# A change to a kernel

A Trainium2 kernel in raw Bass. Each change is traced through the code before it is run; then its result is given, and at the end why.

## The inputs

From the reference program:

~~~python
kernel_name = 'mk_cond_seq_d2_seqx_r4_4821d2'
~~~

The reference program's inputs, by name, type and shape:

~~~text
x: float32 [8, 512, 256]
cond_256: float32 [8, 64]
L0_cond_norm_w: float32 [256, 64]
L0_cond_up_w: float32 [2048, 256]
L0_cond_down_w: float32 [256, 1024]
L1_cond_attn_gamma_w: float32 [256, 64]
L1_cond_attn_beta_w: float32 [256, 64]
L1_cond_W_q: float32 [256, 256]
L1_cond_W_k: float32 [256, 256]
L1_cond_W_v: float32 [256, 256]
L1_cond_W_o: float32 [256, 256]
L1_cond_attn_alpha_w: float32 [256, 64]
L1_cond_ffn_gamma_w: float32 [256, 64]
L1_cond_ffn_beta_w: float32 [256, 64]
L1_cond_gate_w: float32 [1024, 256]
L1_cond_hidden_w: float32 [1024, 256]
L1_cond_out_w: float32 [256, 1024]
L1_cond_out_b: float32 [256]
L1_cond_ffn_alpha_w: float32 [256, 64]
~~~

## The kernel

This version passes the check below. Parts that the changes do not touch are left out, as marked.

~~~python
import concourse.bass as bass
from concourse import mybir
from contextlib import ExitStack
def cond_seq_kernel(nc, x_tok, xT, condT, vec_wT, up_wT, down_wT, wqT, wkT, wvT, woT, gate_wT, hidden_wT,
                    out_wT, out_b, out):
    f32 = mybir.dt.float32
    f32r = mybir.dt.float32r
    bf16 = mybir.dt.bfloat16
    ALU = mybir.AluOpType
    ACT = mybir.ActivationFunctionType
    AX = mybir.AxisListType
    P = 128
    B = condT.shape[1]
    C = condT.shape[0]
    D = vec_wT.shape[2]
    KD = D // P
    S = xT.shape[0] * P // B
    T = S // P
    FF = down_wT.shape[0]
    KF = FF // P
    NH = gate_wT.shape[1] // P
    HD = 16
    G = 4
    J = 4
    GP = G // 2
# ... lines 26 to 30 left out
    ROWS = 3 * HD
    SROWS = ROWS + 2
    ctx = ExitStack()
    with ctx:
        def sb(stack, name, shape, dt=f32, side="left"):
            return stack.enter_context(nc.sbuf_tensor(name, shape, dt, side=side))
        def sem(name):
            return ctx.enter_context(nc.semaphore(name))
# ... lines 39 to 43 left out
        single = [ctx.enter_context(nc.psum_tensor(f"bank{i}", [P, W], f32)) for i in range(6)]
        raw_pair = ctx.enter_context(nc.psum_tensor("raw_pair", [P, 2, W], f32))
        psum = [s[:] for s in single] + [raw_pair[:, half, :] for half in range(2)]
# ... lines 47 to 51 left out
        gate_w = [sb(ctx, f"gate_w{i}", [P, KD, NH * P], f32r) for i in range(2)]
        hidden_w = [sb(ctx, f"hidden_w{i}", [P, KD, NH * P], f32r) for i in range(2)]
        out_w = [sb(ctx, f"out_w{i}", [P, NH, D], f32r) for i in range(2)]
# ... lines 55 to 57 left out
        wo = [sb(ctx, f"wo{i}", [P, GP, D], f32r) for i in range(2)]
        x_in = sb(ctx, "x_in", [P, T, KD, P])
        xa_part = [sb(ctx, f"xa_part{i}", [P, KD, S], f32r) for i in range(2)]
# ... lines 61 to 69 left out
        o_st = sb(staged, "o_st", [P, GP, D], side="right")
        staged.close()
        q_stack = sb(ctx, "q_stack", [P, 2 * G, S], f32r, side="right")
        k_stack = sb(ctx, "k_stack", [P, 2 * G, S], f32r, side="right")
        split = sb(ctx, "split", [P, 8, S], f32r, side="right")
# ... lines 75 to 82 left out
        out_st = up_st[:, 1, :].rearrange("p (k n) -> p k n", k=NH)
# ... lines 84 to 101 left out
        alpha_stored = sem("alpha_stored")
        down_steps = sem("down_steps")
        mean_summed = sem("mean_summed")
        late = [(q_st, wq, wqT), (k_st, wk, wkT), (v_st, wv, wvT), (o_st, wo, woT),
# ... lines 106 to 117 left out
        up_val_done = sem("up_val_done")
        gelu_done = sem("gelu_done")
        h_done = sem("h_done")
# ... lines 121 to 126 left out
        x1_done = sem("x1_done")
# ... lines 128 to 135 left out
        CREDIT1 = {x_split: 1, x_scaled: 2, gelu_done: 2, h_done: 2, quantised: 1, down_done: 2, x1_done: 4, ms_done: 1, rstd_done: 2, ms2_done: 1,
# ... lines 137 to 140 left out
        ones_ready = sem("ones_ready")
# ... lines 142 to 148 left out
        pair_free = [sem("bank_a_free"), sem("bank_b_free")]
# ... lines 150 to 163 left out
        score_full = sem("score_full")
        exp_done = sem("exp_done")
# ... lines 166 to 191 left out
        CREDIT2 = {pair_free[0]: 1, pair_free[1]: 1, raw_read: 1, exp_done: 1, pv_done: 2, o_read: 1, on_low: 1,
                   shift_loaded: 1, prod_low: 1, q_in_low: 1, f_in_low: 2,
                   x2_done[0]: 1, x2_done[1]: 1, y_done: 2, y_stored[0]: 1, y_stored[1]: 1}
        def credited(s, value):
            return value + CREDIT1.get(s, CREDIT2.get(s, 0))
# ... lines 197 to 221 left out
        gate_bank = psum[0:2]
        val_bank = psum[2:4]
        down_bank = psum[5]
        xn_bank = psum[4]
        UP, TURN, DOWN, NORM, STORE = 1, 3, 3, 4, 5
        STEPS = B * T + STORE
        def load_tile(sp, n):
# ... lines 229 to 237 left out
            if live(n, 0):
                if n > T:
                    sp.wait_ge(x1_done, credited(x1_done, n - T))
                sp.dma_start(xt[:, n % (T + 1), :], x_tok[n // T, n % T * P:(n % T + 1) * P, :]) \
                    .then_inc(xt_loaded[n % (T + 1)], 16)
        def act_tile(act, n):
            def act_gelu(j):
# ... lines 245 to 247 left out
                act.wait_ge(h_done, credited(h_done, 2 * m + j - 1))
                nc.scalar.activation(gelu[:, j, :], gate_bank[j][:], ACT.Gelu, scale=rstd[:, m % 2:m % 2 + 1]) \
                    .then_inc(gelu_done, 1)
            if live(n, NORM):
                m = n - NORM
                act.wait_ge(x1_done, credited(x1_done, m + 1))
# ... lines 254 to 290 left out
        def pool_tile(pool, n):
            if live(n, 0):
                if n >= 2:
                    pool.wait_ge(up_val_done, 2 * n - 2)
# ... lines 295 to 297 left out
                pool.wait_ge(gelu_done, credited(gelu_done, 2 * n - 2))
                pool.wait_ge(h_done, credited(h_done, 2 * n - 2))
# ... lines 300 to 308 left out
        def pe_tile(pe, n):
# ... lines 310 to 320 left out
            def up_gate(j):
                up(j, 0, gate_bank, FF, gelu_done, up_gate_done)
            def up_value(j):
                up(j, 1, val_bank, 0, h_done, up_val_done)
# ... lines 325 to 330 left out
            if live(n, DOWN):
# ... lines 332 to 335 left out
                pe.wait_ge(x1_done, credited(x1_done, m))
# ... lines 337 to 350 left out
        def dve_tile(dve, n):
            if live(n, 0):
                dve.wait_ge(x_scaled, credited(x_scaled, n + 1))
                if n >= 2:
                    dve.wait_ge(up_val_done, 2 * n - 2)
# ... lines 356 to 359 left out
            def gate(j):
                m = n - UP
                dve.wait_ge(up_val_done, 2 * m + j + 1)
                dve.wait_ge(gelu_done, credited(gelu_done, 2 * m + j + 1))
                nc.vector.scalar_tensor_tensor(h[:, j * W:(j + 1) * W], val_bank[j][:],
                                               rstd[:, m % 2:m % 2 + 1], gelu[:, j, :], ALU.mult, ALU.mult) \
                    .then_inc(h_done, 1)
# ... lines 367 to 373 left out
            if live(n, DOWN):
# ... lines 375 to 381 left out
                nc.vector.scalar_tensor_tensor(x1t[:, m % T, :], down_bank[:, 0:D], dequant[:, m % 2:m % 2 + 1],
                                               xt[:, m % (T + 1), :], ALU.mult, ALU.add).then_inc(x1_done, 1)
# ... lines 384 to 388 left out
            if live(n, UP):
                m = n - UP
                gate(1)
                dve.wait_ge(h_done, credited(h_done, 2 * m + 2))
# ... lines 393 to 422 left out
        def store_alphas_sp(sp):
            sp.wait_ge(alpha_done, 3)
            sp.dma_start(alpha_dram, alpha_sb[:].rearrange("b a n -> b (a n)")).then_inc(alpha_stored, 16)
        def load_late_sp(sp, numbers):
            for n in numbers:
# ... lines 428 to 431 left out
                wo_rows = woT.rearrange("(g e j d) n -> e j d g n", g=GP, e=2, j=J)
                for j in range(J):
                    for e in range(2):
                        row = 32 * j + HD * e
                        sp.dma_start(o_st[row:row + HD, :, :], wo_rows[e, j]).then_inc(weight_loaded[n], 16)
# ... lines 437 to 485 left out
        def vector_pe(v, k):
            return nc.tensor.matmul(psum[7][:, (v * KD + k) * B:(v * KD + k + 1) * B],
# ... lines 488 to 493 left out
        def vectors_pe(pe):
# ... lines 495 to 500 left out
            for v in range(2):
                last = nc.tensor.matmul(psum[6][0:B, v * D:(v + 1) * D], cond_sb[:], vec_w[:, 5 + v, :],
                                        start=True, stop=True)
            last.then_inc(vectors_done, 1)
        def mean_pe(pe):
            pe.wait_ge(consts_ready, 4)
            pe.wait_ge(down_steps, 1)
            nc.tensor.matmul(psum[5][:, 0:1], ones[:], absum[:], start=True, stop=True).then_inc(mean_summed, 1)
        def vectors_view():
            return psum[7][:, 0:5 * KD * B].rearrange("p (v b) -> p b v", b=B)
# ... lines 511 to 518 left out
        def alphas_dve(dve):
            dve.wait_ge(vectors_done, 3)
            dve.wait_ge(small_loaded, 16 * 2)
            nc.vector.tensor_copy(alpha_sb[:, 0:2, :], psum[6][0:B, :].rearrange("b (a n) -> b a n", a=2)) \
# ... lines 523 to 535 left out
        def down_mean_dve(dve):
            dve.wait_ge(mean_summed, 1)
            nc.vector.tensor_scalar(mean[:], psum[5][:, 0:1], 1.0 / (FF * D), 1e-5, ALU.mult, ALU.max) \
# ... lines 539 to 552 left out
        def phase1_program(eng, tile_step, before):
            for n in range(STEPS):
                before(eng, n)
                tile_step(eng, n)
        PIECES = [(n, part) for n in range(7) for part in range((1, 1, 1, 1, 4, 4, 4)[n])]
        def pieces_at(n):
            return [i for i in range(len(PIECES)) if n == (3 + i if i < 2 else 5 + (i - 2) // 2)]
# ... lines 560 to 566 stand in the diff
        def before_sp(sp, n):
            if n == 1:
                load_up_sp(sp)
            elif n == 2:
                load_down_sp(sp)
                load_late_sp(sp, (0, 1, 2, 3))
            elif n == 3:
                sp.wait_ge(up_low, len(CHUNKS))
                load_late_sp(sp, (4, 5))
            elif n == T + 2:
                sp.wait_ge(down_steps, 6)
                load_late_sp(sp, (6,))
            elif n == 2 * T:
                store_alphas_sp(sp)
            elif n == XA_AT:
                for s in range(2):
                    sp.wait_ge(xa_stored[s], credited(xa_stored[s], 2 * 16))
                load_xa_sp(sp, 0)
            elif n == XA_NEXT_AT:
                for s in range(2):
# ... lines 587 to 592 stand in the diff
                    sp.wait_ge(pair_free[w], credited(pair_free[w], 1))
                    stack_dma(sp, 0, w, half, r)
        def before_act(act, n):
            if n == 0:
                load_small_act(act)
            elif n == 1:
                for i in range(len(CHUNKS)):
                    up_high_act(act, i)
            for i in pieces_at(n):
                late_high_act(act, i)
            if n == SPLIT_AT:
                split_xa_act(act, 0)
            for w in range(2):
                if n == QK_AT[w] + 1:
# ... lines 607 to 614 stand in the diff
        def before_pool(pool, n):
            if n == 0:
                constants_pool(pool)
            for i in pieces_at(n - 1):
                late_low_pool(pool, i)
# ... lines 620 to 625 stand in the diff
        def before_pe(pe, n):
            if n == 0:
                scale_pe(pe)
            elif n == 4:
                vectors_pe(pe)
            for w in range(2):
                if n == QK_AT[w]:
                    pe.wait_ge(par_ready, 2)
                    pe.wait_ge(alpha_done, 3)
                    qk_pe(pe, 0, 0, w, 0, psum[6 + w])
                if n == HALF_AT:
# ... lines 637 to 652 stand in the diff
            elif n == 1:
                for i in range(len(CHUNKS)):
                    up_low_dve(dve, i)
            elif n == STORE:
                vectors_dve(dve)
                alphas_dve(dve)
            for w in range(2):
# ... lines 660 to 675 stand in the diff
        x1_in = sb(ctx, "x1_in", [P, T, D])
        xf_part = [sb(ctx, f"xf_part{i}", [P, KD, S], f32r) for i in range(2)]
        x2 = sb(ctx, "x2", [P, T, D])
        o_sb = sb(ctx, "o_sb", [P, S])
        o_tok = sb(ctx, "o_tok", [P, S])
        o_pair = sb(ctx, "o_pair", [P, S])
        inv_sum = sb(ctx, "inv_sum", [P, S // 32, 1])
# ... lines 683 to 687 left out
        score_bank = psum[0:3]
        ab = psum[3:5]
        o_bank = psum[5]
        SOFTMAX_SCALE = HD ** -0.5
# ... lines 692 to 694 left out
        HALVES = 2 * G * T
        SHIFTS = 8 * 16
        STACK = 12 * 16
        RESERVED = NH - 2
        def staging(m, w, early=False):
            if m == 0 or early:
                return split[:, 2 + w, :], split[:, 6 + w, :]
            return hid[0][:, RESERVED + w, :], hid[1][:, RESERVED + w, :]
        PROJECTION = [(a, m, k) for k in range(KD) for a, m in PARTS]
        def qk_pe(pe, c, m, w, use, bank=None):
            bank = ab[w] if bank is None else bank
            pe.wait_ge(q_in_low, credited(q_in_low, c + 1))
            pe.wait_ge(pair_free[w], credited(pair_free[w], use))
# ... lines 708 to 712 left out
        def qk_act(act, m, w, use, bank=None, early=False):
# ... lines 714 to 717 left out
        def qk_dve(dve, m, w, n, bank=None, early=False):
# ... lines 719 to 721 left out
            nc.vector.scalar_tensor_tensor(low, bank[:], SOFTMAX_SCALE if w == 0 else 1.0, high.bitcast(f32),
                                           ALU.mult, ALU.subtract).then_inc(pair_free[w], 1)
        def stack_dma(eng, m, w, half, r, early=False):
            part = ((0, 0, 1), (0, 1, 0))[w][r]
            eng.dma_start((q_stack, k_stack)[w][64 * half + r:64 * half + ROWS:ROWS // HD, G * m:G * m + G, :]
                          .bitcast(f32), staging(m, w, early)[part][64 * half:64 * half + 64, :].bitcast(f32)) \
                .then_inc(stacked[m], 16)
        def stack_sp(sp, m, uses, scores=None, all_rows=False, early=False):
            for w in range(2):
                sp.wait_ge(pair_free[w], credited(pair_free[w], uses[w] + 1))
                if scores is not None:
                    sp.wait_ge(score_full, scores)
                for r in range(ROWS // HD - (2 if w == 1 and not all_rows else 0)):
                    for half in range(2):
                        stack_dma(sp, m, w, half, r, early)
        def stack_act(act, m, half, use, scores=None):
            act.wait_ge(pair_free[1], credited(pair_free[1], use + 1))
            if scores is not None:
                act.wait_ge(score_full, scores)
            for r in range(ROWS // HD - 2, ROWS // HD):
                stack_dma(act, m, 1, half, r)
        def v_pe(pe, c, m, use):
            pe.wait_ge(q_in_low, credited(q_in_low, c + 1))
            pe.wait_ge(pair_free[m], credited(pair_free[m], use))
# ... lines 746 to 751 left out
        def v_act(act, c, m, use):
            act.wait_ge(pv_done, credited(pv_done, c * 16))
            act.wait_ge(pair_full[m], use + 1)
            nc.scalar.activation(v_ext[:, m * HALF:(m + 1) * HALF, :, 0:HD],
                                 ab[m][:].rearrange("p (t h d) -> p t h d", t=HALF, d=HD), ACT.Copy) \
                .then_inc(pair_free[m], 1)
# ... lines 758 to 801 left out
        def shift_dma(eng, g, part, i):
# ... lines 803 to 805 left out
            eng.dma_start(dst[:, :, :, i, :].bitcast(f32), shift_rows[first:first + J * T, :]) \
                .then_inc(shift_loaded, 16)
        def shift_sp(sp, b, g, blocks=P // 32):
            sp.wait_ge(shift_turned, b * G + (g + 1))
            for part in range(2):
                for i in range(blocks):
                    shift_dma(sp, g, part, i)
# ... lines 813 to 832 left out
        def values_pe(pe, b, g, kt, v_use=None):
            if v_use is not None:
                m = kt // HALF
                pe.wait_ge(pair_free[m], credited(pair_free[m], v_use[m] + 1))
# ... lines 837 to 839 left out
            for j in range(J):
                last = nc.tensor.matmul(o_bank[32 * j:32 * j + HD + 1, :], v_ext[:, kt, J * g + j, :],
# ... lines 842 to 847 left out
        def sums_dve(dve, b, g):
# ... lines 849 to 851 left out
            nc.vector.transpose(o_tok[:], o_bank[:]).then_inc(o_read, 1)
        def divide_dve(dve, b, g):
            blocks = o_tok[:].rearrange("p (q d) -> p q d", d=32)
            dve.wait_ge(o_read, credited(o_read, b * G + (g + 1)))
            nc.vector.reciprocal(inv_sum[:], blocks[:, :, HD:HD + 1]).then_inc(norm_steps, 1)
            dve.wait_ge(norm_steps, b * (2 * G) + (2 * g + 1))
            pairs = o_pair[:].rearrange("p (q e d) -> p q e d", e=2, d=HD)
            nc.vector.tensor_tensor(pairs[:, :, g % 2, :], blocks[:, :, 0:HD],
                                    inv_sum[:].broadcast_to([P, S // 32, HD]), ALU.mult).then_inc(norm_steps, 1)
        def turn_dve(dve, b, gp):
            dve.wait_ge(norm_steps, b * (2 * G) + (4 * gp + 4))
            dve.wait_ge(on_low, credited(on_low, b * GP + gp))
            nc.vector.transpose(o_sb[:], o_pair[:]).then_inc(on_done, 1)
        def normalise_act(act, b, gp, wo_use=None):
            act.wait_ge(on_done, b * GP + (gp + 1))
            if wo_use is not None:
                act.wait_ge(pair_free[1], credited(pair_free[1], wo_use + 1))
            nc.scalar.activation(split[:, gp, :], o_sb[:], ACT.Copy).then_inc(on_high, 1)
        def normalise_pool(pool, b, gp):
            pool.wait_ge(on_high, b * GP + (gp + 1))
# ... lines 872 to 879 left out
        def wo_pe(pe, c, t, use):
            m = t // HALF
            if t == 0:
                pe.wait_ge(on_low, credited(on_low, c * GP + GP))
            if t % HALF == 0:
                pe.wait_ge(pair_free[m], credited(pair_free[m], use))
            steps = [(a, wp, gp) for gp in range(GP) for a, wp in PARTS]
            for i, (a, wp, gp) in enumerate(steps):
                last = nc.tensor.matmul(ab[m][:, (t % HALF) * D:(t % HALF + 1) * D],
                                        split[:, 4 * a + gp, t * P:(t + 1) * P], wo[wp][:, gp, :],
# ... lines 890 to 892 left out
        def wo_dve(dve, c, m, use):
# ... lines 894 to 896 left out
            nc.vector.tensor_tensor(by_tiles(scratch[m]), bank_view(m),
                                    aalpha[:].unsqueeze(1).broadcast_to([P, HALF, D]), ALU.mult) \
                .then_inc(pair_free[m], 1)
        def x2_dve(dve, c, m, use, rows=None):
# ... lines 901 to 903 left out
            dve.wait_ge(pair_free[m], credited(pair_free[m], use + 1))
# ... lines 905 to 919 left out
        def scaled_wo_pool(pool, step):
            halves_of = [x_in[:, 2 * n:2 * n + 2, :, :].rearrange("p t k n -> p t (k n)") for n in range(2)]
            scale = aalpha[:].unsqueeze(1).broadcast_to([P, GP, D])
            if step < 2:
                pool.wait_ge(aalpha_loaded, B * 16)
                nc.gpsimd.tensor_tensor(halves_of[step], wo[step][:].bitcast(f32), scale, ALU.mult) \
                    .then_inc(alpha_product, 1)
            elif step == 2:
                pool.wait_ge(alpha_product, 2)
                nc.gpsimd.tensor_tensor(halves_of[0], halves_of[0], halves_of[1], ALU.add).then_inc(alpha_product, 1)
            else:
                pool.wait_ge(scaled_high, 1)
                nc.gpsimd.tensor_tensor(wo[1][:], halves_of[0], wo[0][:].bitcast(f32), ALU.subtract) \
                    .then_inc(scaled_low, 1)
        def scaled_wo_act(act):
            act.wait_ge(alpha_product, 3)
            nc.scalar.activation(wo[0][:], x_in[:, 0:2, :, :].rearrange("p t k n -> p t (k n)"), ACT.Copy) \
# ... lines 937 to 958 left out
        def xf_pe(pe, c, use, normed=None):
            pe.wait_ge(xn3_done, 2 * c + 2)
            for k in range(KD):
                pe.wait_ge(pair_free[k], credited(pair_free[k], use[k]))
# ... lines 963 to 968 left out
        def xf_dve(dve, c, use, splits):
# ... lines 970 to 972 left out
            nc.vector.tensor_scalar(x_in[:, :, 0, :], ab[0][:].rearrange("p (t n) -> p t n", t=T),
                                    affine[:, 0:1], affine[:, KD:KD + 1], ALU.mult, ALU.add).then_inc(pair_free[0], 1)
        def xf_act(act, c, use, splits):
# ... lines 976 to 982 left out
            nc.scalar.activation(x_in[:, :, 1, :], ab[1][:].rearrange("p (t n) -> p t n", t=T), ACT.Identity,
                                 bias=affine[:, KD + 1:KD + 2], scale=affine[:, 1:2]).then_inc(pair_free[1], 1)
        def xf_pool(pool, c, use, order):
            for k in order:
                pool.wait_ge(pair_free[k], credited(pair_free[k], use[k] + 1))
# ... lines 988 to 990 left out
        def work_bank(n, f, spare):
            return psum[n] if spare and f % 2 == 1 else ab[n]
        def hidden_pe(pe, c, n, f, use, spare=False):
            order = (0, 1) if spare else (1, 0)
            pe.wait_ge(f_in_high, KD * (c + 1))
            pe.wait_ge(pair_free[n], credited(pair_free[n], use + (max(f - 1, 0) if spare else f)))
# ... lines 997 to 1003 left out
        def gate_act(act, c, f, use, spare=False):
            act.wait_ge(pair_full[0], use + (f + 1))
            if f > 0:
                act.wait_ge(pair_free[1], credited(pair_free[1], use + f))
            nc.scalar.activation(scratch[0][:], work_bank(0, f, spare)[:], ACT.Tanh, scale=0.5).then_inc(tanh_done, 1)
        def gate_dve(dve, c, f, spare=False):
            dve.wait_ge(tanh_done, c * NH + (f + 1))
            nc.vector.scalar_tensor_tensor(scratch[0][:], scratch[0][:], 1.0, work_bank(0, f, spare)[:], ALU.add, ALU.mult) \
                .then_inc(pair_free[0], 1)
        def product_dve(dve, c, f, use, spare=False):
            dve.wait_ge(pair_free[0], credited(pair_free[0], use + (f + 1)))
            dve.wait_ge(prod_low, credited(prod_low, c * NH + f))
            dve.wait_ge(pair_full[1], use + (f + 1))
            nc.vector.scalar_tensor_tensor(scratch[1][:], scratch[0][:], 0.5, work_bank(1, f, spare)[:], ALU.mult, ALU.mult) \
                .then_inc(pair_free[1], 1)
        def product_act(act, c, f, use, staged):
            if f == RESERVED:
                act.wait_ge(stacked[1], staged * STACK)
            act.wait_ge(pair_free[1], credited(pair_free[1], use + (f + 1)))
            nc.scalar.activation(hid[0][:, f, :], scratch[1][:], ACT.Copy).then_inc(prod_high, 1)
        def product_pool(pool, c, f):
            pool.wait_ge(prod_high, c * NH + (f + 1))
            nc.gpsimd.tensor_tensor(hid[1][:, f, :], scratch[1][:], hid[0][:, f, :].bitcast(f32), ALU.subtract) \
                .then_inc(prod_low, 1)
        def out_pe(pe, c, t, half, use):
            m = t // HALF
            if half == 0 and t % HALF == 0:
                pe.wait_ge(pair_free[m], credited(pair_free[m], use))
            pe.wait_ge(prod_low, credited(prod_low, c * NH + NH // 2 * (half + 1)))
            steps = [(a, wp, f) for f in range(NH) for a, wp in PARTS]
            n = len(steps) // 2
            for i in range(half * n, half * n + n):
                a, wp, f = steps[i]
                last = nc.tensor.matmul(ab[m][:, (t % HALF) * D:(t % HALF + 1) * D], hid[a][:, f, t * P:(t + 1) * P],
# ... lines 1038 to 1040 left out
        def out_dve(dve, c, m, use):
            dve.wait_ge(fscale_loaded, (c + 1) * 16)
            dve.wait_ge(prod_low, credited(prod_low, c * NH + NH))
            dve.wait_ge(pair_full[m], use + 1)
            nc.vector.tensor_tensor(by_tiles(scratch[m]), bank_view(m),
                                    fscale[:].unsqueeze(1).broadcast_to([P, HALF, D]), ALU.mult).then_inc(pair_free[m], 1)
        def out_pool(pool, c, m, use):
            pool.wait_ge(x2_biased, c + 1)
            pool.wait_ge(pair_free[m], credited(pair_free[m], use + 1))
# ... lines 1050 to 1055 stand in the diff
            return {"xf": 6, "ffn": 8, "out": 24} if following else {"xf": 7, "ffn": 9, "out": 25}
        def plan(ffn, following):
            table = [[] for _ in range(HALVES)]
            if ffn:
# ... lines 1060 to 1070 stand in the diff
                at_h = stages(following)
                table[at_h["xf"]] = [("xf",)]
                for f in range(NH):
                    table[at_h["ffn"] + 2 * f] = [("gate", f)]
                    table[at_h["ffn"] + 2 * f + 1] = [("hidden", f)]
                for n, pieces in enumerate(OUT_PIECES if following else OUT_PIECES[:LAST_PIECES]):
                    table[at_h["out"] + n] = [("out", t, half) for t, half in pieces]
            return table
        def uses(ffn, following):
            order = ["qk1"] * ffn + ["v"] + ["wo"] * ffn + ["qk0"] * (following > 0) + ["xf"] * ffn
            at = {stage: (n, n) for n, stage in enumerate(order)}
            n = len(order)
            at["hidden"] = n
            at["out"] = n + NH
            return at, (n + NH + 1 if ffn else n)
# ... lines 1086 to 1093 stand in the diff
            for i in range(FILL):
                nc.tensor.matmul(ab[1][:], wo[0][:, i % GP, 0:P], wo[1][:, 0:2, :].rearrange("p g n -> p (g n)"),
                                 start=(i == 0), stop=(i == FILL - 1))
        def fill_last_pe(pe, h, u, at):
            if h == LAST_FILLS[0]:
                pe.wait_ge(pair_free[0], credited(pair_free[0], u + at["wo"][0] + 1))
            for i in range(LAST_FILL):
                nc.tensor.matmul(ab[0][:], wo[0][:, i % GP, 0:P], wo[1][:, 0:2, :].rearrange("p g n -> p (g n)"),
                                 start=(i == 0), stop=(i == LAST_FILL - 1))
        def fill_pe(pe, h, u, at, count):
            if h == FILL_FIRST:
                pe.wait_ge(pair_free[0], credited(pair_free[0], u + at["v"][0] + 1))
            if h == FILL_NEXT:
                pe.wait_ge(pair_free[0], credited(pair_free[0], u + at["qk0"][0] + 1))
            for i in range(count):
                nc.tensor.matmul(ab[0][:], wo[0][:, i % GP, 0:P], wo[1][:, 0:2, :].rearrange("p g n -> p (g n)"),
                                 start=(i == 0), stop=(i == count - 1))
        BEFORE = 2
# ... lines 1112 to 1114 left out
        def excursion_pe(pe, b, h, ffn, following):
            g, kt = h // 2 // T, h // 2 % T
            rb, rg, e = raw_at(b, h + AHEAD)
            raws = following or h + AHEAD < RAWS * G
            for x in range(2):
                score_pe(pe, b, g, kt, 2 * (h % 2) + x)
                if raws and ffn:
# ... lines 1122 to 1138 stand in the diff
                if not following and h in LAST_FILLS:
                    fill_last_pe(pe, h, u, at)
                for p in table[h]:
                    if p[0] == "qk":
                        qk_pe(pe, b if p[1] == 1 else b + 1, p[1], p[2], u + at[f"qk{p[1]}"][p[2]])
                    elif p[0] == "v":
                        v_pe(pe, b, p[1], u + at["v"][p[1]])
                    elif p[0] == "wo":
                        wo_pe(pe, b - 1, p[1], u + at["wo"][p[1] // HALF])
                    elif p[0] == "xf":
                        xf_pe(pe, b - 1, both(u, at["xf"]))
                    elif p[0] == "out":
# ... lines 1151 to 1159 stand in the diff
                    if p[0] == "gate":
                        gate_act(act, b - 1, p[1], u + at["hidden"])
                    elif p[0] == "qk" and p[1:] != (1, 0):
                        if not ffn and p[2] == 0:
                            act.wait_ge(stacked[1], STACK)
                        qk_act(act, p[1], p[2], u + at[f"qk{p[1]}"][p[2]])
                for x in range(2):
                    exp_act(act, b, g, kt, 2 * (h % 2) + x)
                for p in done:
                    if p[0] == "hidden":
                        product_act(act, b - 1, p[1], u + at["hidden"], b + 1)
                        if not following and p[1] == 3:
                            scaled_wo_act(act)
                if ffn and h == 0:
# ... lines 1174 to 1182 stand in the diff
                for m in range(2):
                    if ffn and h == WO_AT + 1 + m:
                        squares_act(act, b - 1, m)
                if ffn and h == WO_AT + 3:
                    normed_act(act, b - 1)
                if ffn and h == at_h["xf"]:
                    xf_act(act, b - 1, both(u, at["xf"]), b + 2 if following else b + 1)
                if not ffn and h % RAWS == RAWS - 3:
# ... lines 1191 to 1199 stand in the diff
                    if p in (("qk", 1, 1), ("qk", 0, 1)):
                        qk_dve(dve, p[1], 1, 4 * b + (2 if p[1] == 1 else 4))
                    elif p[0] == "wo" and p[1] % HALF == HALF - 1:
                        wo_dve(dve, b - 1, p[1] // HALF, u + at["wo"][p[1] // HALF])
                        if p[1] == T - 1:
                            x2_dve(dve, b - 1, 1, u + at["wo"][1])
                    elif p[0] == "hidden":
                        product_dve(dve, b - 1, p[1], u + at["hidden"])
                    elif p[0] == "out" and p[1] % HALF == HALF - 1 and p[2] == 1:
# ... lines 1209 to 1212 left out
                if h < HALVES and (following or h + AHEAD < RAWS * G):
# ... lines 1214 to 1220 left out
                if ffn and h == WO_AT + 1:
                    x2_dve(dve, b - 1, 0, u + at["wo"][0])
                if ffn and h == WO_AT + 3:
                    normed_dve(dve, b - 1)
                if ffn and h == at_h["xf"] + 1:
                    xf_dve(dve, b - 1, both(u, at["xf"]), b + 2 if following else b + 1)
                for p in done:
                    if p[0] == "gate":
                        gate_dve(dve, b - 1, p[1])
                    elif p == ("qk", 0, 0):
                        qk_dve(dve, 0, 0, 4 * b + 4)
                if h < HALVES and h % 8 == 0 and (g > 0 or ffn):
                    sums_dve(dve, *last_of(b, g))
                if h == 0 and ffn:
                    divide_dve(dve, *last_of(b, g))
                if ffn and h == 0:
                    qk_dve(dve, 1, 0, 4 * b + 2)
                if h == 0 and ffn:
                    turn_dve(dve, b - 1, GP - 1)
                if h % 8 == 1 and g > 0:
# ... lines 1241 to 1247 stand in the diff
                done = table[h - 1] if h > 0 else []
                if ffn and h == 1:
# ... lines 1250 to 1256 stand in the diff
                if ffn and h == at_h["xf"]:
                    xf_pool(pool, b - 1, both(u, at["xf"]), (1, 0))
                    bias_pool(pool, b - 1)
                for p in done:
                    if p[0] == "hidden":
                        product_pool(pool, b - 1, p[1])
                        if not following and p[1] < 4:
                            scaled_wo_pool(pool, p[1])
                    elif p[0] == "out" and p[1] % HALF == HALF - 1 and p[2] == 1:
                        out_pool(pool, b - 1, p[1] // HALF, u + at["out"])
# ... lines 1267 to 1270 left out
            sp.dma_start(fbias[:], alpha_dram[c, 2 * D:3 * D].partition_broadcast(P)).then_inc(fbias_loaded, 16)
        def sp_fscale(sp, c):
            sp.wait_ge(y_done, credited(y_done, 2 * c))
            sp.dma_start(fscale[:], alpha_dram[c, D:2 * D].partition_broadcast(P)).then_inc(fscale_loaded, 16)
        def sp_store(sp, c):
            for m in range(2):
# ... lines 1277 to 1283 stand in the diff
            blocks = P // 32 if ffn else P // 64
            shift_sp(sp, b, 1, blocks)
            if ffn:
                sp.wait_ge(f_in_low, credited(f_in_low, b * KD))
            sp_x1(sp, b)
            if following > 1:
                sp.wait_ge(q_in_low, credited(q_in_low, b + 2))
                load_xa_sp(sp, b + 2)
            if ffn:
                sp.wait_ge(x2_biased, b)
            sp_fbias(sp, b)
            shift_sp(sp, b, 2, blocks)
            if following:
                stack_sp(sp, 0, both(u, at["qk0"]), b * 64 + 32)
            if ffn:
                sp_fscale(sp, b - 1)
            shift_sp(sp, b, 3, blocks)
            if following:
                shift_sp(sp, b + 1, 0, blocks)
            if ffn:
                sp_store(sp, b - 1)
        END = BEFORE + USES_FIRST + (B - 2) * USES_LOOP + uses(True, 0)[1]
        LAST_OUT = BEFORE + USES_FIRST + (B - 2) * USES_LOOP + uses(True, 0)[0]["out"]
# ... lines 1307 to 1314 stand in the diff
            for t in range(T):
                sp.wait_ge(x1_stored[t], credited(x1_stored[t], B * 16))
        def sp_after(sp):
            sp_fscale(sp, B - 1)
            for t in range(T):
# ... lines 1320 to 1326 left out
        def act_after(act):
            normalise_act(act, B - 1, GP - 1)
            for m in range(2):
                squares_act(act, B - 1, m, x1_in, (o_tok, o_pair)[m])
            normed_act(act, B - 1, x1_in, last_normed_rows)
            xf_act(act, B - 1, (END, END), B)
            for f in range(NH):
                gate_act(act, B - 1, f, END + 1, True)
# ... lines 1335 to 1342 stand in the diff
            xf_pool(pool, B - 1, (END, END), (1,))
            bias_pool(pool, B - 1, x1_in)
            for f in range(NH):
# ... lines 1346 to 1355 stand in the diff
                a, wp = part
                last = nc.tensor.matmul(LAST_WO_BANKS[t][:, 0:D], split[:, 4 * a + gp, t * P:(t + 1) * P], wo[wp][:, gp, :],
                                        start=(gp == 0 and part == PARTS[0]), stop=(gp == GP - 1 and part == PARTS[-1]))
                if gp == GP - 1 and part == PARTS[-1]:
                    last.then_inc(last_wo_full, 1)
# ... lines 1361 to 1367 left out
        def fill_last(pe, count):
            for i in range(count):
                nc.tensor.matmul(psum[2][:], wo[0][:, i % GP, 0:P], wo[1][:].rearrange("p g n -> p (g n)"),
                                 start=(i == 0), stop=(i == count - 1))
        def last_out_pe(pe, t, half):
            pe.wait_ge(prod_low, credited(prod_low, (B - 1) * NH + NH // 2 * (half + 1)))
            steps = [(a, wp, f) for f in range(NH) for a, wp in PARTS]
            n = len(steps) // 2
            for i in range(half * n, half * n + n):
                a, wp, f = steps[i]
                last = nc.tensor.matmul(LAST_BANKS[t][:, 0:D], hid[a][:, f, t * P:(t + 1) * P], out_w[wp][:, f, :],
# ... lines 1379 to 1381 left out
        def first_hidden_pe(pe, c, use):
            pe.wait_ge(f_in_high, KD * (c + 1))
            for n in range(2):
                pe.wait_ge(pair_free[n], credited(pair_free[n], use))
# ... lines 1386 to 1395 left out
        def pe_after(pe):
            pe.wait_ge(raw_read, credited(raw_read, B * RAWS * G))
            pe.wait_ge(pair_free[0], credited(pair_free[0], END))
            pe.wait_ge(exp_done, credited(exp_done, B * 64 - 2))
            pe.wait_ge(scaled_low, 1)
            pe.wait_ge(on_low, credited(on_low, (B - 1) * GP + 1))
# ... lines 1402 to 1407 left out
            pe.wait_ge(on_high, B * GP)
            for part in PARTS[:2]:
                last_wo_pe(pe, GP - 1, part)
            pe.wait_ge(on_low, credited(on_low, B * GP))
            last_wo_pe(pe, GP - 1, PARTS[2])
# ... lines 1413 to 1418 left out
            for f in range(1, NH):
                for n in range(2):
                    hidden_pe(pe, B - 1, n, f, END + 1, True)
            for half in range(2):
                for t in range(T):
# ... lines 1424 to 1431 stand in the diff
            scaled = (o_tok, o_pair)[t % 2][:, 0:D]
            nc.vector.tensor_tensor(scaled, LAST_BANKS[t][:, 0:D], fscale[:], ALU.mult).then_inc(out_scaled, 1)
            dve.wait_ge(x2_biased, B)
            dve.wait_ge(out_scaled, t + 1)
            nc.vector.tensor_tensor(x1_in[:, t, :], x1_in[:, t, :], scaled, ALU.add).then_inc(out_added, 1)
        def last_split_dve(dve):
            dve.wait_ge(on_high, B * GP)
            nc.vector.tensor_tensor(split[:, 4 + GP - 1, :], o_sb[:], split[:, GP - 1, :].bitcast(f32), ALU.subtract) \
                .then_inc(on_low, 1)
        def last_xf_dve(dve):
            dve.wait_ge(pair_free[0], credited(pair_free[0], END + 1))
# ... lines 1443 to 1445 left out
        def dve_after(dve):
# ... lines 1447 to 1455 left out
            last_xf_dve(dve)
            for f in range(NH):
                gate_dve(dve, B - 1, f, True)
                product_dve(dve, B - 1, f, END + 1, True)
            for t in range(T):
# ... lines 1461 to 1467 stand in the diff
                batch(eng, B - 2 + n, BEFORE + USES_FIRST + (B - 3 + n) * USES_LOOP, True, 1 - n)
            after(eng)
        with nc.Block() as block:
            @block.sync
            def _(sp):
                phase2_program(sp, sp_before, sp_batch, sp_after)
            @block.scalar
            def _(act):
                phase2_program(act, act_before, act_batch, act_after)
            @block.gpsimd
            def _(pool):
                phase2_program(pool, pool_before, pool_batch, pool_after)
            @block.tensor
            def _(pe):
                phase2_program(pe, pe_before, pe_batch, pe_after)
            @block.vector
            def _(dve):
                phase2_program(dve, dve_before, dve_batch, dve_after)
# ... lines 1486 to 1516 left out
~~~

## The check

Each version is built for the chip and then run in the instruction-level simulator with its race detector on. The run must end, and the outputs must be finite and agree with the reference within bounds. A version can fail by a data race, a semaphore race, a deadlock, NaN or inf, wrong values, a read of memory that it has not written, or a refusal by the build. The simulator fills memory that was never written with NaN and refuses most reads of bytes that still belong to an earlier tile.

## Change 1, to the kernel above

~~~diff
--- before.py
+++ after.py
@@ -560,7 +560,7 @@
         XA_AT, SPLIT_AT, ONES_AT, QK_AT, STACK_AT = 11, 13, (15, 16), (16, 17), 19
         RAWS_AT, XA_NEXT_AT = 23, 17
         HALF_AT, HALF_BANK = B * T + DOWN - 1, (psum[3], psum[2])
-        DRAIN_FILL = 6
+        EARLY, SHIFT_AT = 3, B * T
         def raws_before(n):
             return (n - RAWS_AT,) if 0 <= n - RAWS_AT < AHEAD else ()
         STACK_SP = [(0, half, r) for half in range(2) for r in range(ROWS // HD)] + [(1, half, 0) for half in range(2)]
@@ -587,6 +587,9 @@
                     sp.wait_ge(xa_stored[s], credited(xa_stored[s], 4 * 16))
                 sp.wait_ge(q_in_low, credited(q_in_low, 1))
                 load_xa_sp(sp, 1)
+            elif n == SHIFT_AT:
+                sp.wait_ge(alpha_stored, 16)
+                shift_sp(sp, 0, 0)
             elif 0 <= n - STACK_AT < 4:
                 sp.wait_ge(stack_ones, 2)
                 for w, half, r in STACK_SP[2 * (n - STACK_AT):2 * (n - STACK_AT) + 2]:
@@ -607,8 +610,12 @@
                     act.wait_ge(alpha_stored, 16)
                     qk_act(act, 0, w, 0, psum[6 + w])
                 if n == HALF_AT + w:
+                    if w == 0:
+                        act_batch(act, 0, BEFORE, False, 2, (0,))
                     act.wait_ge(stacked[0], STACK)
                     qk_act(act, 1, w, 1, HALF_BANK[w], True)
+            if HALF_AT < n < HALF_AT + EARLY:
+                act_batch(act, 0, BEFORE, False, 2, (n - HALF_AT,))
             if n in (STACK_AT, STACK_AT + 1):
                 act.wait_ge(stack_ones, 2)
                 stack_act(act, 0, n - STACK_AT, 0)
@@ -620,6 +627,9 @@
             for k in range(KD):
                 if n == SPLIT_AT + 1 + k:
                     split_first_pool(pool, k)
+            if n == HALF_AT:
+                pool.wait_ge(up_val_done, 2 * B * T)
+                nc.gpsimd.memset(v_ext[:, :, :, HD:HD + 1], 1.0).then_inc(ones_ready, 1)
             for half in range(2):
                 if n == ONES_AT[half]:
                     nc.gpsimd.memset(k_stack[:, G * half:G * (half + 1), :].bitcast(f32), 1.0).then_inc(stack_ones, 1)
@@ -637,16 +647,15 @@
                     if w == 0:
                         pe.wait_ge(gelu_done, credited(gelu_done, 2 * B * T))
                         pe.wait_ge(h_done, credited(h_done, 2 * B * T))
+                        pe_batch(pe, 0, BEFORE, False, 2, (0,))
                     qk_pe(pe, 0, 1, w, 1, HALF_BANK[w])
-            if n > HALF_AT:
-                drain_fill_pe(pe)
+            if HALF_AT < n < HALF_AT + EARLY:
+                if n == HALF_AT + 1:
+                    pe.wait_ge(pair_free[1], credited(pair_free[1], 2))
+                pe_batch(pe, 0, BEFORE, False, 2, (n - HALF_AT,))
             for e in raws_before(n):
                 for half in (1, 0):
                     raw_pe(pe, *raw_at(0, e), half)
-        def drain_fill_pe(pe):
-            for i in range(DRAIN_FILL):
-                nc.tensor.matmul(psum[0][:], wo[0][:, i % GP, 0:P], wo[1][:, 0:2, :].rearrange("p g n -> p (g n)"),
-                                 start=(i == 0), stop=(i == DRAIN_FILL - 1))
         def before_dve(dve, n):
             if n == 0:
                 scale_dve(dve)
@@ -660,16 +669,22 @@
                 if n == QK_AT[w] + 1:
                     qk_dve(dve, 0, w, 0, psum[6 + w])
                 if n == HALF_AT + w:
+                    if w == 0:
+                        dve_batch(dve, 0, BEFORE, False, 2, (0,))
                     qk_dve(dve, 1, w, 2, HALF_BANK[w], True)
+            if HALF_AT < n < HALF_AT + EARLY:
+                if n == HALF_AT + 1:
+                    nc.vector.memset(o_bank[:], 0.0)
+                dve_batch(dve, 0, BEFORE, False, 2, (n - HALF_AT,))
             for e in raws_before(n):
                 b, g, r = raw_at(0, e)
                 maximum_dve(dve, b, g, r)
                 if r == RAWS - 1:
                     shift_dve(dve, b, g)
         phase1.close()
-        hid = [sb(ctx, f"hid{i}", [P, NH, S], f32r) for i in range(2)]
         v_ext = sb(ctx, "v_ext", [P, T, G * J, HD + 1])
         probs = sb(ctx, "probs", [P, 2 * J, S])
+        hid = [sb(ctx, f"hid{i}", [P, NH, S], f32r) for i in range(2)]
         aalpha = sb(ctx, "aalpha", [P, D])
         fscale = sb(ctx, "fscale", [P, D])
         fbias = sb(ctx, "fbias", [P, D])
@@ -1050,6 +1065,7 @@
             nc.gpsimd.tensor_tensor(halves(x2, m), halves(x2, m), by_tiles(scratch[m]), ALU.add).then_inc(y_done, 1)
         WO_AT = 2
         QK0_AT, TO_STACK = (4, 5), 16
+        V_FIRST, QK0_FIRST = (1, 3), (7, 9)
         OUT_PIECES = ([(0, 0)], [(2, 0)], [(0, 1)], [(1, 0)], [(1, 1)], [(2, 1)], [(3, 0)], [(3, 1)])
         LAST_PIECES = 5
         def stages(following):
@@ -1060,11 +1076,11 @@
                 table[0] = [("qk", 1, 0), ("qk", 1, 1)]
                 table[1] = [("v", 0), ("v", 1)]
             else:
-                table[0] = [("v", 0)]
-                table[1] = [("v", 1)]
+                for m in range(2):
+                    table[V_FIRST[m]] = [("v", m)]
             if following:
                 for w in range(2):
-                    table[QK0_AT[w]] = [("qk", 0, w)]
+                    table[(QK0_AT if ffn else QK0_FIRST)[w]] = [("qk", 0, w)]
             if ffn:
                 table[WO_AT] = [("wo", 0), ("wo", 1)]
                 table[WO_AT + 1] = [("wo", 2), ("wo", 3)]
@@ -1086,8 +1102,8 @@
         def both(u, stage):
             return tuple(u + n for n in stage)
         FILL = 3
-        LONG_FILLS = {6: 2, 20: 7}
-        FILL_FIRST, FILL_NEXT = 3, QK0_AT[1] + 1
+        LONG_FILLS = {20: 7}
+        FILL_FIRST, FILL_NEXT = V_FIRST[1] + 2, QK0_FIRST[1] + 2
         LAST_FILLS, LAST_FILL = (4, 5, 6), 2
         def fill_behind_pe(pe, u, at):
             pe.wait_ge(pair_free[1], credited(pair_free[1], u + at["xf"][1] + 1))
@@ -1122,17 +1138,22 @@
                     raw_pe(pe, rb, rg, e, 1 - x)
                 elif raws:
                     raw_half_pe(pe, rb, rg, e, 1 - x, h)
-        def pe_batch(pe, b, u, ffn, following):
+        def pe_batch(pe, b, u, ffn, following, hs=None):
             table, at = plan(ffn, following), uses(ffn, following)[0]
-            for h in range(HALVES):
+            for h in hs or range(HALVES):
+                if h == HALVES:
+                    break
                 excursion_pe(pe, b, h, ffn, following)
-                if not ffn and h == 1:
+                if not ffn and h == 2:
+                    pe.wait_ge(x1_done, credited(x1_done, B * T))
+                    pe.wait_ge(ones_ready, 1)
+                if not ffn and h == V_FIRST[1]:
                     pe.wait_ge(xa_done, credited(xa_done, B * T))
                 n = h // 2
                 if h % 2 == 0 and (n > 0 or ffn):
                     pb, pg = last_of(b, n // T) if n % T == 0 else (b, n // T)
                     values_pe(pe, pb, pg, (n - 1) % T, both(u, at["v"]) if n in (1, 1 + HALF) else None)
-                if not ffn and not table[h] and (h % 2 == 1 or h in LONG_FILLS):
+                if not ffn and h >= EARLY and not table[h] and (h % 2 == 1 or h in LONG_FILLS):
                     fill_pe(pe, h, u, at, LONG_FILLS.get(h, FILL))
                 if ffn and following and h == stages(following)["xf"] + 1:
                     fill_behind_pe(pe, u, at)
@@ -1151,9 +1172,9 @@
                         out_pe(pe, b - 1, p[1], p[2], u + at["out"])
                     else:
                         hidden_pe(pe, b - 1, 0 if p[0] == "gate" else 1, p[1], u + at["hidden"])
-        def act_batch(act, b, u, ffn, following):
+        def act_batch(act, b, u, ffn, following, hs=None):
             table, at, at_h = plan(ffn, following), uses(ffn, following)[0], stages(following)
-            for h in range(HALVES):
+            for h in hs or range(HALVES):
                 g, kt = h // 2 // T, h // 2 % T
                 done = table[h - 1] if h > 0 else []
                 for p in done:
@@ -1174,9 +1195,10 @@
                     qk_act(act, 1, 0, u + at["qk1"][0])
                 if ffn and h == 1:
                     normalise_act(act, b - 1, GP - 1)
-                if h in (1, 2):
-                    v_act(act, b, h - 1, u + at["v"][h - 1])
-                if following and h == 2:
+                for m in range(2):
+                    if h == (1 + m if ffn else V_FIRST[m] + 1):
+                        v_act(act, b, m, u + at["v"][m])
+                if following and h == (2 if ffn else V_FIRST[1] + 1):
                     split_xa_act(act, b + 1)
                 if g == 2 and h % 8 == 2:
                     normalise_act(act, b, 0, u + at["wo"][1] if ffn else None)
@@ -1191,9 +1213,9 @@
                     shift_act(act, *raw_at(b, h - 1 + AHEAD)[:2])
                 if following and h in (TO_STACK, TO_STACK + 1):
                     stack_act(act, 0, h - TO_STACK, u + at["qk0"][1], b * 64 + 32)
-        def dve_batch(dve, b, u, ffn, following):
+        def dve_batch(dve, b, u, ffn, following, hs=None):
             table, at, at_h = plan(ffn, following), uses(ffn, following)[0], stages(following)
-            for h in range(HALVES + 1):
+            for h in hs or range(HALVES + 1):
                 g = h // 2 // T
                 done = table[h - 1] if h > 0 else []
                 for p in done:
@@ -1241,7 +1263,7 @@
                     divide_dve(dve, b, g - 1)
                 if h % 8 == 2 and g == 2:
                     turn_dve(dve, b, 0)
-        def pool_batch(pool, b, u, ffn, following):
+        def pool_batch(pool, b, u, ffn, following, hs=None):
             table, at, at_h = plan(ffn, following), uses(ffn, following)[0], stages(following)
             for h in range(HALVES + 1):
                 g = h // 2 // T
@@ -1250,7 +1272,7 @@
                     normalise_pool(pool, b - 1, GP - 1)
                 if g == 2 and h % 8 == 2:
                     normalise_pool(pool, b, 0)
-                if following and h == 2:
+                if following and h == (2 if ffn else V_FIRST[1] + 1):
                     split_xa_pool(pool, b + 1)
                 if ffn and h == WO_AT + 3:
                     rstd_pool(pool, b - 1)
@@ -1277,7 +1299,7 @@
                 sp.wait_ge(y_done, credited(y_done, 2 * c + (m + 1)))
                 sp.dma_start(out[c, m * HALF * P:(m + 1) * HALF * P, :].rearrange("(t p) n -> p t n", p=P),
                              halves(x2, m)).then_inc(y_stored[m], 16)
-        def sp_batch(sp, b, u, ffn, following):
+        def sp_batch(sp, b, u, ffn, following, hs=None):
             at = uses(ffn, following)[0]
             if ffn:
                 stack_sp(sp, 1, both(u, at["qk1"]), all_rows=True)
@@ -1307,8 +1329,6 @@
         LAST_BANKS = (psum[2], psum[5], psum[6], psum[7])
         def sp_before(sp):
             phase1_program(sp, load_tile, before_sp)
-            sp.wait_ge(alpha_stored, 16)
-            shift_sp(sp, 0, 0)
             stack_sp(sp, 1, (1, 1), all_rows=True, early=True)
             for s in range(2):
                 sp.wait_ge(xa_stored[s], credited(xa_stored[s], B * T // 2 * 16))
@@ -1335,8 +1355,6 @@
                 product_act(act, B - 1, f, END + 1, B)
         def pool_before(pool):
             phase1_program(pool, pool_tile, before_pool)
-            pool.wait_ge(x1_done, credited(x1_done, B * T))
-            nc.gpsimd.memset(v_ext[:, :, :, HD:HD + 1], 1.0).then_inc(ones_ready, 1)
         def pool_after(pool):
             rstd_pool(pool, B - 1)
             out_pool(pool, B - 2, 1, LAST_OUT)
@@ -1346,10 +1364,6 @@
                 product_pool(pool, B - 1, f)
         def pe_before(pe):
             phase1_program(pe, pe_tile, before_pe)
-            pe.wait_ge(gelu_done, credited(gelu_done, 2 * B * T))
-            pe.wait_ge(h_done, credited(h_done, 2 * B * T))
-            pe.wait_ge(pair_free[1], credited(pair_free[1], 2))
-            pe.wait_ge(x1_done, credited(x1_done, B * T))
         LAST_WO_BANKS = (psum[6], psum[7], psum[3], psum[1])
         def last_wo_pe(pe, gp, part):
             for t in range(T):
@@ -1424,8 +1438,6 @@
                     last_out_pe(pe, t, half)
         def dve_before(dve):
             phase1_program(dve, dve_tile, before_dve)
-            nc.vector.memset(o_bank[:], 0.0)
-            dve.wait_ge(ones_ready, 1)
         def last_out_dve(dve, t):
             dve.wait_ge(fscale_loaded, B * 16)
             dve.wait_ge(out_full, t + 1)
@@ -1461,7 +1473,7 @@
                 last_out_dve(dve, t)
         def phase2_program(eng, before, batch, after):
             before(eng)
-            batch(eng, 0, BEFORE, False, 2)
+            batch(eng, 0, BEFORE, False, 2, range(EARLY, HALVES + 1))
             with eng.Fori(0, B - 3) as i:
                 batch(eng, i + 1, i * USES_LOOP + (BEFORE + USES_FIRST), True, 2)
             for n in range(2):
~~~

### Trace

1. Hunks in the diff's order.
- Constants: `DRAIN_FILL` goes; `EARLY = 3` and `SHIFT_AT = B * T` arrive.
- SP: `shift_sp(sp, 0, 0)` moves to step B*T (q_stack, shift_loaded).
- ACT, PE, DVE: `*_batch(..., (0,))`, then h = 1, 2, run inside phase 1 at HALF_AT, +1, +2 (score banks psum[0:3], probs, exp_done).
- Pool: the ones memset of v_ext moves to HALF_AT, behind up_val_done.
- PE: `drain_fill_pe` goes. DVE: the o_bank (psum[5]) memset moves to HALF_AT + 1.
- Allocation: v_ext and probs now come before hid.
- Plan: V_FIRST (1, 3), QK0_FIRST (7, 9), and new fill indices.
- The batch functions gain `hs`; pe_batch gains a break and waits. v_act and split_xa move.
- The `*_before` functions lose the moved code.
- phase2_program passes `range(EARLY, HALVES + 1)` for batch 0.

2. Step range. STEPS = B*T + 5, so n ends at B*T + 4. HALF_AT = B*T + 3 - 1 = B*T + 2. The early calls therefore fall on n = B*T+2, +3, +4 with h = 0, 1, 2. All three exist, and `(0,)` is a non-empty tuple, so `hs or ...` takes it. Batch 0 resumes at h = 3 with none skipped.

3. Banks of the early scores. Does h = 0 or 1 overwrite phase 1 banks still being read? Before h = 0, PE waits gelu_done and h_done for 2*B*T, which ends the readers of gate banks 0, 1 and value banks 2, 3. `qk_pe(pe, 0, 1, 1, ...)` then uses psum[2], and PE waits `pair_free[1], 2` before h = 1. ACT's read of psum[2] is not itself that increment; the lines tying qk_act to qk_dve are partly left out, but `high.bitcast(f32)` is an input of the DVE op, so DVE likely waits for ACT. Closed.

4. o_bank memset. psum[5] is also down_bank. The last live DOWN step is n - 3 = B*T - 1, so n = B*T + 2 = HALF_AT. DVE reads it in dve_tile(HALF_AT) and memsets it later, in before_dve(HALF_AT + 1); the waits between the two are left out. The PE write came before that read. The first values_pe is at h = 2, behind `x1_done` for B*T. That count does not cover the memset. The following maximum_halves_dve increments raw_one_read and raw_read, which PE's next raws presumably wait on, but those lines are left out. No fault is shown.

5. v_ext and probs over phase 1 memory. The Pool memset waits `up_val_done, 2 * B * T`; the exps follow scores that follow all of h_done. Which phase 1 tensors lie underneath is left out. The sizes, for T = 4, S = 512, are 4*16*17*4 = 4352 bytes and 8*512*4 = 16384 bytes. The waits fit a region of up weights. Nothing printed contradicts that.

6. V moves. PE computes v(0) at h = 1 into ab[0] = psum[3], after pair_free[0] reaches 2. ACT copies it at h = 2, and values_pe at h = 2 waits `v_use[0] + 1`. v(1) goes to psum[4] at h = 3, behind xa_done for B*T; ACT copies it at h = 4, and values at n = 3 (h = 6) waits for it. Use numbers are unchanged: v is use 0 and qk0 is use 1. The fills begin at h = 5, with FILL_FIRST = 5 and FILL_NEXT = 11, both odd with empty table rows. Closed.

7. SP at B*T. Could shift_sp block something PE needs? load_tile has no x tile to load at n = B*T, though its last transposes come behind shift_sp, and shift_turned comes from steps starting at RAWS_AT = 23. The early stack transfers for m = 1 follow phase 1 and need pair_free increments at HALF_AT and +1, which do not depend on them. No cycle is printed.

8. The new range. HALVES = 2*4*4 = 32, so `range(EARLY, HALVES + 1)` gives 3..32. Does each engine tolerate h = 32?
- DVE looped over `range(HALVES + 1)` before, and its per-half work has `h < HALVES` guards.
- Pool ignores hs and loops as before. SP does not loop on it.
- PE has `if h == HALVES: break`.
- ACT has `for h in hs or range(HALVES):` followed directly by `g, kt = h // 2 // T, h // 2 % T`. There is no break. Previously h stopped at 31.

9. ACT at h = 32, b = 0: g = 16 // 4 = 4, kt = 0. `done = table[31]` exists and is empty for ffn = False. Next comes the unguarded
`for x in range(2): exp_act(act, b, g, kt, 2 * (h % 2) + x)`
that is exp_act(act, 0, 4, 0, 0) and exp_act(act, 0, 4, 0, 1). Every line of act_batch is printed, either in the listing or in the diff, so no guard is unseen in the loop. exp_act's own body is left out. A batch has 32*2 = 64 exps, confirmed by `b * 64 + 32` and `B * 64 - 2`. These two are extra exps numbered 64 and 65 in flat counting, the same as batch 1's (g = 0, kt = 0) pair.

10. Can ACT hang there? If exp_act waits for the flat score count, it needs score_full = 65, which PE supplies in batch 1 at h = 0. In batch 1 ACT issues exp before qk_act at h = 0, so PE needs nothing from ACT in between. The extra exps then proceed, and no deadlock follows.

11. Consequence. After the extra pair exp_done stands at 66, while the real exps 64 and 65 of batch 1 are still to run on ACT. There are three score banks (`score_bank = psum[0:3]`), so PE must reuse the bank of score 64 three scores later, behind exp_done of 65. The duplicate satisfies that wait. PE may then write the bank while ACT still reads it for the real exp 64. Every later exp_done count is two too high as well, so values_pe may read probs before the exp that fills them has run. The Trainium skill's PSUM page says TensorE writing and ScalarE reading one bank and quadrant together is a collision, and asks for a semaphore guard by bank. The guard now points at the wrong exp.

12. Could another edge restore the order? The waits seen between PE and ACT at each score in that stretch are score_full (PE to ACT) and exp_done (ACT to PE). Others, such as pair_full, pv_done and pair_free, occur only at some halves and do not cover every score. The shift of two persists through the Fori loop, so many accesses are exposed.

13. Ranking. The surplus pair of exps at h = 32 of batch 0 is certain from the printed loop. It first shows as an unordered PE write against an ACT read of a score bank, or ACT's probs write against a PE read, in batch 1. Wrong values could follow, but the race detector should meet the access first. A hang inside exp_act's unseen waits is less likely. The forecast is a data race.

Verdict before the run: it fails with a data race (chance of passing: 6 in 100).

### Result

The version failed with a data race.

~~~text
PsumBankConflict: PSUM bank conflict (core 0): Activation READ(bank1) and the earlier PE WRITE(bank1) both use PSUM bank 1, partitions 0-31, and nothing orders them: the earlier instruction is PE instruction #1417 and engine Activation is only synchronized with PE instructions through #1415.
Prior Instruction I-5280 :  PE Matmult wait:S[exp_done]>=R[PE_tmp_5260] out=[dt.float32@bank1_set:[[512, 128], [1, 512]]] in=[dt.float32r@q_stack_set+262144:[[4096, 50], [1, 512]], dt.float32r@k_stack_set+262144:[[4096, 50], [1, 128]]] start_tensor_calc=True stop_tensor_calc=True tile_size=(64, 128) tile_position=(64, 0)  update:S[score_full]++1
Current Instruction I-1797 : ACT Activation wait:S[score_full]>=65 out=[dt.float32@probs_set:[[4096, 128], [1, 512]]] in=[dt.float32@bank1_set:[[512, 128], [1, 512]], 0, 1, 0] func=ActivationFunctionType.Exp  update:S[exp_done]++1
~~~

## Trying a fix

Steps 8 and 9 name it: `act_batch` lacks the `if h == HALVES:` break of `pe_batch`. I-1797, waiting `score_full` >= 65, is the surplus `exp_act(act, 0, 4, 0, 0)`; its own bank 1 read, likely of 64 modulo 3, meets PE instruction #1417, likely batch 1's second score.

~~~diff
--- before.py
+++ after.py
@@ -1176,4 +1176,6 @@
             table, at, at_h = plan(ffn, following), uses(ffn, following)[0], stages(following)
             for h in hs or range(HALVES):
+                if h == HALVES:
+                    break
                 g, kt = h // 2 // T, h // 2 % T
                 done = table[h - 1] if h > 0 else []
~~~

ACT again issues 64 exps for batch 0, so `exp_done` and the reads of the score banks match PE's waits. DVE still gets its h = 32, which it ran before. The break adds no wait and no memory. The main risk is a second fault behind the first, in the early `o_bank` memset or in `v_ext` and `probs` placed over phase 1 memory. Both look ordered, so a pass is likely. Chance of passing: 87 in 100.

The patched version passed the check.

The pass confirms that stopping ACT at h = 31 removes the reported conflict and that nothing behind it fails the check; it does not prove each moved hunk alone, and the patched version was not run on a chip. The patch cures the fault, adds no order and gives up nothing of the change. By the printed lines a guard on the `exp_act` pair would also do; it was not run. The batch of each score and the bank rule rest on left-out lines, as the try's "likely" says.

## Why change 1 failed

The deciding rule is in the Trainium skill's PSUM page: a TensorE write and a ScalarE read must not meet in one bank and quadrant, so semaphores have to guard by bank. Before the change, `for h in range(HALVES):` in `act_batch` kept ACT's exps equal in number to PE's scores. By that page a chip would be harmed too, and the surplus `exp_done` increments would also loosen PE's later waits (not run).

The trace in hindsight. The forecast of a data race was right; steps 8 and 9 decided it and hold, and so does the count of 66 in step 11. Step 11 described a later collision, PE overtaking "the real exp 64"; the message instead reports a surplus exp itself, likely the first of the pair, against an earlier PE write. Step 11's route was not reached and rests on the left-out bank index and `exp_done` wait. Step 10's doubt about a hang settles as far as the run went: a race came first. Steps 4 and 5 rested partly on left-out lines; the pass of the patched version settles them for the simulator.

To carry over. When one explicit range replaces each engine's own default loop bound, run its last value through every engine's loop body and check that each has work due there, guards the work that is not due, or stops. A producer that breaks and a consumer that neither stops nor guards its work leaves surplus instructions, whose waits the next batch can meet.
